# A change to a kernel

A Trainium2 kernel in raw Bass. Each change is traced through the code before it is run; then its result is given, and at the end why.

## The inputs

From the reference program:

~~~python
kernel_name = 'mk_flamingo_gated_d2_seqx_r8_4375a6'
~~~

The reference program's inputs, by name, type and shape:

~~~text
x: float32 [16, 56, 128]
ctx_1024: float32 [16, 1500, 128]
mask_BxS2_bf0: bool [16, 1500]
g_xattn: float32 [2]
g_ffn: float32 [2]
L0_xattn_Wq: float32 [128, 1024]
L0_xattn_Wkv: float32 [128, 2048]
L0_xattn_Wout: float32 [1024, 128]
L0_xattn_bout: float32 [128]
L0_ffn_gate_w: float32 [8, 128]
L0_ffn_gate_b: float32 [8]
L0_ffn_w1: float32 [8, 128, 128]
L0_ffn_b1: float32 [8, 128]
L0_ffn_w2: float32 [8, 128, 128]
L0_ffn_b2: float32 [8, 128]
L0_ffn_w3: float32 [8, 128, 128]
L0_ffn_b3: float32 [8, 128]
L1_xattn_Wq: float32 [128, 128]
L1_xattn_bq: float32 [128]
L1_xattn_Wkv: float32 [128, 256]
L1_xattn_bkv: float32 [256]
L1_xattn_Wout: float32 [128, 128]
L1_xattn_bout: float32 [128]
L1_ffn_P_w: float32 [64, 128]
L1_ffn_U1: float32 [12, 64]
L1_ffn_U2: float32 [12, 64]
L1_ffn_U3: float32 [12, 64]
L1_ffn_W1: float32 [12, 128, 128]
L1_ffn_W2: float32 [12, 128, 128]
L1_ffn_b2: float32 [12, 128]
~~~

## The kernel

This version passes the check below. Parts that the changes do not touch are left out, as marked.

~~~python
from contextlib import ExitStack
import concourse.bass as bass
from concourse import mybir
F32 = mybir.dt.float32
F32R = mybir.dt.float32r
BF16 = mybir.dt.bfloat16
U8 = mybir.dt.uint8
ALU = mybir.AluOpType
ACT = mybir.ActivationFunctionType
AX = mybir.AxisListType.X
P = 128
B, SQ, SK, D = 16, 56, 1500, 128
TOK = B * SQ
NT = TOK // P
HALVES = ((0, 4), (4, 3))
H = 16
DH0 = 64
DH1 = D // H
EPS = 1e-5
BIG = 1e30
KPQ = -(-SK // SQ)
LASTQ = SK - (KPQ - 1) * SQ
QG = 8
NG = SQ // QG
GK = QG * KPQ
CK = GK // 2
UNITS = ((0, 2), (2, 2), (4, 2), (6, 1))
NU = len(UNITS)
SLOTS = 2
AHEAD = 4
KT = 12
SKP = KT * P
HG = 4
GH = H // HG
GROWS = GH * DH1
MASK_ROW = 3 * GROWS
MAX_ROW = MASK_ROW + 1
QCOLS = GH * SQ
PAIRS = H // 2
PQ = 2 * SQ
KC = 3
VH = DH1 + 1
VW = 160
PGROUPS = ((0, 3, 0, 0), (3, 3, 32, 0), (6, 3, 64, 0), (9, 3, 96, 0), (12, 2, 0, 3 * SQ), (14, 2, 32, 3 * SQ))
PBLOCKS = 5
PROWS = (P, P, P, 64, 64)
SCALE1 = float(DH1) ** -0.5
E0, E1 = 8, 12
TOPK1 = 3
PADDR = 64
MIX_TILES = ((0, 1), (2, 3), (4, 5, 6))
MIX = [(t, e4) for tiles in MIX_TILES for e4 in range(E1 // 4) for t in tiles]
def raw(ap):
    return ap.bitcast(F32)
def build(nc, a, out):
    ctx = ExitStack()
    with ctx:
        def sem(name):
            return ctx.enter_context(nc.semaphore(name))
        def sb(name, shape, dt=F32, scope=ctx):
            return scope.enter_context(nc.sbuf_tensor(name, shape, dt))
        bank = [ctx.enter_context(nc.psum_tensor(f"bank{i}", [P, 512], F32)) for i in range(4)]
        wide = [ctx.enter_context(nc.psum_tensor(f"wide{i}", [P, 2, 512], F32)) for i in range(2)]
        PS = [bank[0][:, :], bank[1][:, :], bank[2][:, :], bank[3][:, :],
              wide[0][:, 0, :], wide[0][:, 1, :], wide[1][:, 0, :], wide[1][:, 1, :]]
        x = sb("x", [P, NT, D])
        xn = sb("xn", [P, NT, D])
# ... lines 68 to 96 left out
        G = sb("G", [P, H, D], scope=one)
        M = sb("M", [P, H, D], scope=one)
# ... lines 99 to 141 left out
        V = [sb(f"V{s}", [P, KT, VW], scope=two) for s in range(SLOTS)]
# ... lines 143 to 147 left out
        two.close()
        four = ExitStack()
        f1 = sb("f1", [P, E1, D], scope=four)
        f2 = sb("f2", [P, E1, D], scope=four)
        pwT = sb("pwT", [P, PADDR], scope=four)
        uT = sb("uT", [PADDR, 3 * E1], scope=four)
        fb2 = sb("fb2", [E1, D], scope=four)
        xaT = sb("xaT", [PADDR, TOK], scope=four)
        z = sb("z", [P, NT * 3, E1], scope=four)
        zl = sb("zl", [P, NT * 3, E1], scope=four)
        ez = sb("ez", [P, NT * 3, E1], scope=four)
        sel = sb("sel", [P, NT * 3, E1], scope=four)
        pk = sb("pk", [P, NT * 3, E1], scope=four)
        C = sb("C", [P, NT * 3, E1], scope=four)
        top1 = sb("top1", [P, NT * 3], scope=four)
        top2 = sb("top2", [P, NT * 3], scope=four)
        c3T = sb("c3T", [E1, TOK], scope=four)
        y1 = sb("y1", [P, NT, D], scope=four)
        hg = sb("hg", [P, NT, D], scope=four)
        hT = sb("hT", [P, TOK], scope=four)
        y2 = sb("y2", [P, NT, D], scope=four)
        four.close()
        x_loaded = sem("x_loaded")
        qk_loaded, vo_loaded = sem("qk_loaded"), sem("vo_loaded")
        small_loaded = sem("small_loaded")
        ffn0_loaded = sem("ffn0_loaded")
        ffn1_loaded = sem("ffn1_loaded")
        ctxT_loaded = [sem(f"ctxT_loaded{s}") for s in range(SLOTS)]
        ctxn_loaded = [sem(f"ctxn_loaded{s}") for s in range(SLOTS)]
        v_step = sem("v_step")
        pool_done = sem("pool_done")
        const_done = sem("const_done")
        var_done = sem("var_done")
# ... lines 181 to 204 left out
        k_done, k1_kept, k2_kept = sem("k_done"), sem("k1_kept"), sem("k2_kept")
        v_done, v_kept = sem("v_done"), sem("v_kept")
        kst_loaded = [[sem(f"kst_loaded{s}_{c}") for c in range(KC)] for s in range(SLOTS)]
        qs_done, qm_done = sem("qs_done"), sem("qm_done")
        kones_done, vones_done = sem("kones_done"), sem("vones_done")
        m1_done, m1_kept = sem("m1_done"), sem("m1_kept")
        negm_done, negmT_done = sem("negm_done"), sem("negmT_done")
        c_loaded = [sem(f"c_loaded{s}") for s in range(SLOTS)]
        st_done, exp1_done = sem("st_done"), sem("exp1_done")
        pv_done, pv_bank_free = sem("pv_done"), sem("pv_bank_free")
        sums_done, rden_done, heads_done, oT_done = sem("sums_done"), sem("rden_done"), sem("heads_done"), sem("oT_done")
        xa_done, xa_kept = sem("xa_done"), sem("xa_kept")
        z_done, zsub_done, ez_done = sem("z_done"), sem("zsub_done"), sem("ez_done")
        C_done, c3T_done, c3T_kept = sem("C_done"), sem("c3T_done"), sem("c3T_kept")
        fb_done, fb_kept = sem("fb_done"), sem("fb_kept")
        mix_done, mix_added = sem("mix_done"), sem("mix_added")
        hg_done, hT_done, hT_kept = sem("hg_done"), sem("hT_done"), sem("hT_kept")
        out_done = sem("out_done")
        NUNITS = B * NU
        NTILES = B * KT
        NM = PAIRS * KC
        KDMA = 4
        MIXB = (PS[4], PS[5], PS[6], PS[7], PS[2], PS[3])
        def last_add(m):
            which, n = divmod(m, len(MIX))
            t, e4 = MIX[n]
            tiles = next(tiles for tiles in MIX_TILES if t in tiles)
            before = sum(len(other) for other in MIX_TILES if other[0] < tiles[0])
            return (which * NT + before) * E1 + (4 * e4 + 3) * len(tiles) + tiles.index(t) + 1
        mask_rows = nc.dram_tensor("mask_rows", (B, SKP), F32).ap()
        k12_rows = nc.dram_tensor("k12_rows", (B, P, 2, SKP), F32).ap()
        MB, MB3 = (PS[1], PS[2]), (PS[1], PS[2], PS[0])
        block = ctx.enter_context(nc.Block())
        @block.sync
        def _(sp):
            for name, t in (("wq0", wq0), ("wk0", wk0)):
                sp.dma_start(t[:, :, :], a[name]).then_inc(qk_loaded, 16)
            sp.dma_start(x[:, :, :], a["x"]).then_inc(x_loaded, 16)
            for name, t in (("wv0", wv0), ("wo0", wo0)):
                sp.dma_start(t[:, :, :], a[name]).then_inc(vo_loaded, 16)
            sp.dma_start(ident[:, :], a["ident"]).then_inc(x_loaded, 16)
            sp.dma_start(mask8[:, :], a["mask"]).then_inc(mask_loaded, 16)
            for s in range(SLOTS):
                sp.dma_start(ctxT[s][:, :], a["ctxT"][s]).then_inc(ctxT_loaded[s], 16)
# ... lines 249 to 268 left out
            def stack_keys(b, s, c):
                cols = slice(c * 512, (c + 1) * 512)
                sp.dma_start(raw(kstack[s][MASK_ROW:MASK_ROW + 1, :, cols]),
                             mask_rows[bass.ds(b, 1), cols].unsqueeze(1).to_broadcast([1, HG, 512])).then_inc(kst_loaded[s][c], 16)
                sp.wait_ge(k12_stored[c], (b + 1) * 16)
                for part, src in enumerate((0, 0, 1)):
                    sp.dma_start(raw(kstack[s][part * GROWS:(part + 1) * GROWS, :, cols]),
                                 k12_rows[bass.ds(b, 1), :, src, cols].rearrange("o (g r) n -> r (o g) n", r=GROWS)).then_inc(kst_loaded[s][c], 16)
            def load_max(b, s):
                sp.wait_ge(negmT_done, b + 1)
                dst = qs[s][MAX_ROW:MAX_ROW + 1, :, :, :].rearrange("o g (k h) q -> o (g k) (h q)", k=2)
                for r in range(4):
                    n = min(32, PQ - 32 * r)
                    sp.dma_start(raw(dst[:, :, 32 * r:32 * r + n]), negmT[32 * r:32 * r + PAIRS, 0:n]).then_inc(c_loaded[s], 16)
            sp.wait_ge(mask_stored, 16)
            for s in range(SLOTS):
# ... lines 285 to 290 left out
            def sample(i, s, last):
                b = i * SLOTS + s
                if not (last or (s == 1 and type(b) is int)):
                    sp.wait_ge(v_done, (b + 2) * KC)
                    sp.dma_start(ctxT[1 - s][:, :], a["ctxT"][bass.ds(b + 3, 1)].rearrange("o p n -> (o p) n")).then_inc(ctxT_loaded[1 - s], 16)
                for c in range(KC):
                    if c == 1 and not (last and s == 1):
                        load_max(b + 1, 1 - s)
                    if not last:
                        sp.wait_ge(st_done, b * KT + 4 * (c + 1))
                        stack_keys(b + SLOTS, s, c)
# ... lines 302 to 311 left out
            for n, tiles in enumerate(MIX_TILES):
                sp.wait_ge(x_new, 3 * 2 + n + 1)
                sp.dma_start(out[:, tiles[0]:tiles[-1] + 1, :], x[:, tiles[0]:tiles[-1] + 1, :]).then_inc(out_done, 16)
            sp.wait_ge(out_done, 16 * len(MIX_TILES))
        def keep_v(copy, engine, b, s, c, psum):
            engine.wait_ge(v_done, b * KC + c + 1)
            copy(V[s][:, 4 * c:4 * c + 4, 0:H * VH].rearrange("p t (h e) -> p t h e", e=VH)[:, :, :, 0:DH1],
                 psum.rearrange("p (t h e) -> p t h e", t=4, e=DH1)).then_inc(v_kept, 1)
        @block.gpsimd
        def _(pool):
            for s in range(SLOTS):
                for m, buf in enumerate((qs[s], qm[s])):
                    nc.gpsimd.memset(buf[MASK_ROW:P, :, :, :].bitcast(F32), 0.0).then_inc(pool_done, 1)
                    pool.wait_ge(pool_done, 4 * s + 2 * m + 1)
                    nc.gpsimd.memset(buf[MASK_ROW:MASK_ROW + 1, :, :, :].bitcast(F32), 1.0).then_inc(pool_done, 1)
            for s in range(SLOTS):
                pool.wait_ge(pool_done, 4 * SLOTS + s)
                nc.gpsimd.memset(p0T[s][:, :, :, :], 0.0).then_inc(pool_done, 1)
            pool.wait_ge(pool_done, 5 * SLOTS)
            nc.gpsimd.iota(order_0[:, :, :], [[0, NT], [-1, E0]], base=E0, channel_multiplier=0,
                           allow_small_or_imprecise_dtypes=True).then_inc(order_done, 1)
            nc.gpsimd.iota(order_1[:, :, :], [[0, NT * 3], [-1, E1]], base=E1, channel_multiplier=0,
                           allow_small_or_imprecise_dtypes=True).then_inc(order_done, 1)
            for e in range(2):
                pool.wait_ge(qk_kept[e], H // 2)
            for s in range(SLOTS):
                nc.gpsimd.tensor_copy(qslot[s][:, :], qk[:, s * SQ * H:(s + 1) * SQ * H]).then_inc(qslot_done, 1)
            for e in range(2):
                pool.wait_ge(qk_kept[e], H)
            with pool.Fori(0, B // SLOTS - 1) as i:
                for s in range(SLOTS):
                    b = i * SLOTS + s
                    pool.wait_ge(s0_done, (b + 1) * NU)
                    nc.gpsimd.tensor_copy(qslot[s][:, :], qk[:, bass.ds((b + SLOTS) * (SQ * H), SQ * H)]).then_inc(qslot_done, 1)
            def store_keys(b, c):
                cols = slice(c * 512, (c + 1) * 512)
                pool.wait_ge(k2_kept, b * KC + c + 1)
                pool.dma_start(k12_rows[bass.ds(b, 1), :, :, cols].rearrange("o p k n -> (o p) k n"),
                               raw(k12[:, :, cols])).then_inc(k12_stored[c], 16)
            pool.wait_ge(x_new, 2)
            for s in range(SLOTS):
                nc.gpsimd.memset(kstack[s][MASK_ROW:P, :, :].bitcast(F32), 1.0).then_inc(kones_done, 1)
                pool.wait_ge(kones_done, s + 1)
                nc.gpsimd.memset(V[s][:, :, 0:H * VH].rearrange("p t (h e) -> p t h e", e=VH)[:, :, :, DH1:VH], 1.0).then_inc(vones_done, 1)
                pool.wait_ge(vones_done, 2 * s + 1)
                nc.gpsimd.memset(V[s][:, :, H * VH:VW], 1.0).then_inc(vones_done, 1)
                pool.wait_ge(vones_done, 2 * s + 2)
            for b in range(SLOTS):
                for c in range(KC):
                    store_keys(b, c)
            def expand(dst, b, signal):
                src = q96[:, :, bass.ds(b * SQ, SQ)].bitcast(F32)
                nc.gpsimd.tensor_tensor(dst[0:MASK_ROW, :, :, :], src.unsqueeze(2).to_broadcast([MASK_ROW, HG, GH, SQ]),
                                        own_head[:, :].unsqueeze(1).unsqueeze(3).to_broadcast([MASK_ROW, HG, GH, SQ]),
                                        ALU.mult).then_inc(signal, 1)
            pool.wait_ge(small_loaded, 192)
            pool.wait_ge(q1_kept, HG)
            pool.wait_ge(q2_kept, HG)
            expand(qm[0], 0, qm_done)
            expand(qs[0], 0, qs_done)
            expand(qm[1], 1, qm_done)
            pool.wait_ge(q1_kept, 2 * HG)
            pool.wait_ge(q2_kept, 2 * HG)
            with pool.Fori(0, B // SLOTS - 1) as i:
                for s in range(SLOTS):
                    b = i * SLOTS + s
                    store_keys(b + SLOTS, 0)
                    expand(qs[1 - s], b + 1, qs_done)
                    expand(qm[s], b + SLOTS, qm_done)
                    for c in range(1, KC):
                        store_keys(b + SLOTS, c)
            pool.wait_ge(st_done, (B - SLOTS) * KT)
            expand(qs[1], B - 1, qs_done)
        @block.tensor
        def _(pe):
            def transpose_x(n):
                for j, (t0, nt) in enumerate(HALVES):
                    pe.wait_ge(xn_done, 2 * n + j + 1)
                    for t in range(nt):
                        mm = pe.transpose(PS[4 + j][:, t * P:(t + 1) * P], xn[:, t0 + t, :], ident[:, :])
                    mm.then_inc(xnT_done, 1)
            def add_row(psum, row, n, stop=True):
                return pe.matmul(psum, ones_row[:, :], row, start=False, stop=stop)
            pe.wait_ge(qk_loaded, 32)
            for j in range(4):
                for h in range(4):
                    mm = pe.matmul(PS[j][:, h * D:(h + 1) * D], wq0[:, 4 * j + h, :], wk0[:, 4 * j + h, :], start=True, stop=True)
                mm.then_inc(g_done, 1)
            pe.wait_ge(vo_loaded, 32)
# ... lines 401 to 410 left out
            for n in range(2 * H):
                half, h = divmod(n, H)
                if n >= 4:
                    pe.wait_ge(qk_kept[n % 2], n // 2 - 1)
                pe.matmul(PS[n % 4][:, 0:448], G[:, h, :], xT[:, half * 448:(half + 1) * 448], start=True, stop=True).then_inc(qk_done, 1)
            def scores0(par, u, s):
                first, cnt = UNITS[u]
                for g in range(cnt):
                    grp = first + g
                    i0 = grp * QG
                    kind = 0 if i0 + QG <= LASTQ else (1 if i0 < LASTQ else 2)
                    dst = PS[par][:, g * 256:g * 256 + GK]
                    keys = ctxT[s][:, 0:KPQ * SQ].rearrange("p (t i) -> p i t", i=SQ)[:, i0:i0 + QG, :]
                    pe.matmul(dst, qslot[s][:, i0 * H:(i0 + QG) * H], keys, start=True, stop=False)
                    mm = pe.matmul(dst, pick[:, :], blockm[:, kind, :], start=False, stop=True)
                mm.then_inc(s0_done, 1)
            def transposes0(u, par):
                first, cnt = UNITS[u]
                for g in range(cnt):
                    mm = pe.transpose(PS[2 + par][0:CK, g * P:(g + 1) * P], own[par][:, g, :], ident[:, :])
                mm.then_inc(p0T_done, 1)
            def values0(u, par, s):
                first, cnt = UNITS[u]
                for g in range(cnt):
                    for c in range(2):
                        mm = pe.matmul(PS[4 + 2 * par][:, g * P:(g + 1) * P], ctxn[s][:, 2 * (first + g) + c, :],
                                       p0T[par][:, g, c, :], start=(c == 0), stop=(c == 1))
                mm.then_inc(ac_done, 1)
            def next_sample(s, nxt):
                pe.wait_ge(ctxT_loaded[s], 16 * (nxt + 1))
                pe.wait_ge(qslot_done, nxt * SLOTS + s + 1)
# ... lines 442 to 491 left out
            def width(s):
                return HALVES[s % 2][0] * P, HALVES[s % 2][1] * P
            def layer1(s):
                t0, w = width(s)
                if s >= 2:
                    pe.wait_ge(l1_kept, s - 1)
                pe.matmul(PS[s % 2][:, 0:w], w1[:, s // 2, :], xT[:, t0:t0 + w], start=True, stop=True).then_inc(l1_done, 1)
            def layer2(s):
                t0, w = width(s)
                pe.wait_ge(l1_kept, s + 1)
                if s >= 2:
                    pe.wait_ge(l2_kept, s - 1)
                pe.matmul(PS[2 + s % 2][:, 0:w], w2[:, s // 2, :], h1[s % 2][:, 0:w], start=True, stop=True).then_inc(l2_done, 1)
            def layer3(s):
                t0, w = width(s)
                pe.wait_ge(l2_kept, s + 1)
                if s >= 2:
                    pe.wait_ge(l3_kept, s - 1)
                for t in range(w // P):
                    mm = pe.matmul(PS[4 + s % 2][:, t * P:(t + 1) * P], h2[s % 2][:, t * P:(t + 1) * P], w3[:, s // 2, :], start=True, stop=True)
                mm.then_inc(l3_done, 1)
            def keys(b, s, c, psum):
                if c == 0:
                    if not (type(b) is int and b == 0):
                        pe.wait_ge(v_kept, b * KC)
                else:
                    pe.wait_ge(k2_kept, b * KC + c)
                pe.matmul(psum, wk1[:, :], ctxT[s][:, c * 512:(c + 1) * 512], start=True, stop=True).then_inc(k_done, 1)
            def values(b, s, c, psum):
                if c == 0:
                    pe.wait_ge(k2_kept, (b + 1) * KC)
                else:
                    pe.wait_ge(v_kept, b * KC + c)
                for t in range(4):
                    mm = pe.matmul(psum[:, t * P:(t + 1) * P], ctxT[s][:, (4 * c + t) * P:(4 * c + t + 1) * P], wv1[:, :], start=True, stop=True)
                mm.then_inc(v_done, 1)
            NS = 2 * E0
# ... lines 529 to 563 left out
            PVB = PS[3]
            def maximum(b, s, n, m, first=None):
# ... lines 566 to 578 left out
                pe.matmul(psum[0:PQ, :], q, kstack[s][0:MAX_ROW, pair // 2, c * 512:(c + 1) * 512],
                          start=True, stop=True).then_inc(m1_done, 1)
            def pick_rows(which, j, psum):
                t0, nt = HALVES[j]
                for c in range(PBLOCKS):
                    mm = pe.matmul(psum[:, 0:nt * P], pick_out[0:PROWS[c], which, c, :], pv[0:PROWS[c], c, t0 * P:(t0 + nt) * P],
                                   start=(c == 0), stop=(c == PBLOCKS - 1))
                return mm
            def scores1(s, t):
                for g in range(HG):
                    mm = pe.matmul(wide[t % 2][:, g // 2, (g % 2) * QCOLS:(g % 2 + 1) * QCOLS],
                                   kstack[s][:, g, t * P:(t + 1) * P], qs[s][:, g, :, :], start=True, stop=True)
                mm.then_inc(st_done, 1)
            def values1(s, t):
                p = p1[t % 3][:, :, :].rearrange("p a c -> p (a c)")
                for g, (head, cnt, row, col) in enumerate(PGROUPS):
                    mm = pe.matmul(PVB[row:row + 32, col:col + cnt * SQ], V[s][:, t, VH * head:VH * head + 32],
                                   p[:, head * SQ:(head + cnt) * SQ],
                                   start=(t == 0 and g < 4), stop=(t == KT - 1), skip_group_check=True)
                mm.then_inc(pv_done, 1)
# ... lines 599 to 607 left out
            def body1(i, last):
                for s in range(SLOTS):
                    b = i * SLOTS + s
                    final = last and s == 1
                    for t in range(KT):
# ... lines 613 to 627 left out
                        if not last:
# ... lines 629 to 632 left out
                            if t in (7, 9, 10):
                                values(b + SLOTS, s, (7, 9, 10).index(t), PS[0])
                        if t + 2 == KT and not final:
                            pe.wait_ge(c_loaded[1 - s], 64 * (i + s + 1))
                            pe.wait_ge(qs_done, b + 2)
# ... lines 638 to 650 left out
            pick_rows(0, 1, PS[1]).then_inc(heads_done, 1)
            for j, (t0, nt) in enumerate(HALVES):
                pe.wait_ge(oT_done, j + 1)
                for t in range(nt):
                    dst = PS[2 + j][:, t * P:(t + 1) * P]
                    pe.matmul(dst, oT[:, (t0 + t) * P:(t0 + t + 1) * P], wo1[:, :], start=True, stop=False)
                    mm = add_row(dst, rows[:, D:2 * D], D)
                mm.then_inc(o_done, 1)
            transpose_x(3)
            pe.wait_ge(xT_done, 8)
            pe.wait_ge(ffn1_loaded, 80)
            pe.wait_ge(x_new, 6)
            for j in range(2):
                pe.matmul(PS[2 + j][0:PADDR, 0:448], pwT[:, :], xT[:, j * 448:(j + 1) * 448], start=True, stop=True).then_inc(xa_done, 1)
            pe.wait_ge(xa_kept, 2)
            for t in range(NT):
                mm = pe.matmul(PS[2][:, t * 3 * E1:(t + 1) * 3 * E1], xaT[:, t * P:(t + 1) * P], uT[:, :], start=True, stop=True)
            mm.then_inc(z_done, 1)
            def mixture(which, group, src, w):
                for n, (t, e4) in enumerate(MIX):
                    if t not in MIX_TILES[group]:
                        continue
                    m = which * len(MIX) + n
                    if m >= len(MIXB):
                        pe.wait_ge(mix_added, last_add(m - len(MIXB)))
                    elif m == 4:
                        pe.wait_ge(zsub_done, 1)
                    pe.matmul(MIXB[m % len(MIXB)], src[:, t * P:(t + 1) * P],
                              w[:, 4 * e4:4 * e4 + 4, :].rearrange("p e d -> p (e d)"), start=True, stop=True).then_inc(mix_done, 1)
            def turn_hidden(group):
                tiles = MIX_TILES[group]
                pe.wait_ge(hg_done, group + 1)
                if group >= 2:
                    pe.wait_ge(hT_kept, group - 1)
                for i, t in enumerate(tiles):
                    mm = pe.transpose(PS[group % 2][:, i * P:(i + 1) * P], hg[:, t, :], ident[:, :])
                mm.then_inc(hT_done, 1)
            mixture(0, 0, xT, f1)
            pe.wait_ge(C_done, 1)
            for j, (t0, nt) in enumerate(HALVES):
                for t in range(nt):
                    mm = pe.transpose(PS[j][0:E1, t * P:(t + 1) * P], C[:, 3 * (t0 + t) + 2, :], ident[:, :])
                mm.then_inc(c3T_done, 1)
            pe.wait_ge(c3T_kept, 2)
            for j, (t0, nt) in enumerate(HALVES):
                for t in range(nt):
                    mm = pe.matmul(PS[j][:, t * P:(t + 1) * P], c3T[:, (t0 + t) * P:(t0 + t + 1) * P], fb2[:, :], start=True, stop=True)
                mm.then_inc(fb_done, 1)
            mixture(0, 1, xT, f1)
            mixture(0, 2, xT, f1)
            pe.wait_ge(fb_kept, 2)
            turn_hidden(0)
            turn_hidden(1)
            pe.wait_ge(hT_kept, 1)
            mixture(1, 0, hT, f2)
            turn_hidden(2)
            pe.wait_ge(hT_kept, 3)
            mixture(1, 1, hT, f2)
            mixture(1, 2, hT, f2)
        @block.scalar
        def _(act):
            def norm_parts(n):
                for j, (t0, nt) in enumerate(HALVES):
                    act.wait_ge(var_done, 2 * n + j + 1)
                    nc.scalar.activation(sd[:, t0:t0 + nt], mv[:, t0:t0 + nt, 1], ACT.Sqrt, bias=eps[:, 0:1]).then_inc(sd_done, 1)
                act.wait_ge(xnT_done, 2 * n + 1)
                nc.scalar.copy(xT[:, 0:512], PS[4]).then_inc(xT_done, 1)
            for j in range(4):
                act.wait_ge(g_done, j + 1)
                nc.scalar.mul(G[:, 4 * j:4 * j + 4, :].rearrange("p h d -> p (h d)"), PS[j], DH0 ** -0.5).then_inc(g_kept, 1)
            norm_parts(0)
            act.wait_ge(small_loaded, 192)
            nc.scalar.activation(tg[:, 0:2], gates[:, 0:2], ACT.Tanh).then_inc(ac_bank_free, 1)
            nc.scalar.activation(tg[:, 2:4], gates[:, 2:4], ACT.Tanh).then_inc(ac_bank_free, 1)
            qk_t = qk[:, :].rearrange("p (t h) -> p h t", h=H)
            act.wait_ge(mask_stored, 16)
            for n in range(0, 2 * H, 2):
                half, h = divmod(n, H)
                act.wait_ge(qk_done, n + 1)
                nc.scalar.copy(qk_t[:, h, half * 448:(half + 1) * 448], PS[n % 4][:, 0:448]).then_inc(qk_kept[0], 1)
            def exp0(u, par, n):
                first, cnt = UNITS[u]
                act.wait_ge(max0_done, n + 1)
                for g in range(cnt):
                    ins = nc.scalar.activation(p0[par][:, g, :], PS[par][:, g * 256:g * 256 + GK], ACT.Exp,
                                               bias=nmax0[:, par, g:g + 1], accum_out=psum0[:, par, g:g + 1])
                ins.then_inc(exp0_done, 1)
            def body0(i, last):
                for k in range(SLOTS * NU):
                    n = i * (SLOTS * NU) + k
                    if not (last and k + AHEAD >= SLOTS * NU):
                        act.wait_ge(norm0_done, n + 3)
                        exp0((k + AHEAD) % NU, (k + AHEAD) % 2, n + AHEAD)
                    act.wait_ge(ac_done, n + 1)
                    first, cnt = UNITS[k % NU]
                    start = (i * SLOTS + k // NU) * (SQ * H) + first * P
                    nc.scalar.copy(qk[:, bass.ds(start, cnt * P)], PS[4 + 2 * (k % 2)][:, 0:cnt * P]).then_inc(ac_bank_free, 1)
            exp0(0, 0, 0)
            exp0(1, 1, 1)
            act.wait_ge(norm0_done, 1)
            exp0(2, 0, 2)
            act.wait_ge(norm0_done, 2)
            exp0(3, 1, 3)
            with act.Fori(0, B // SLOTS - 1) as i:
                body0(i, False)
            body0(B // SLOTS - 1, True)
            norm_parts(1)
            act.wait_ge(gate_sub, 1)
            nc.scalar.activation(left[:, :, :], probs[:, :, :], ACT.Exp).then_inc(gate_exp, 1)
            def relu1(s):
                w = HALVES[s % 2][1] * P
                act.wait_ge(l1_done, s + 1)
                if s >= 2:
                    act.wait_ge(l2_done, s - 1)
                nc.scalar.activation(h1[s % 2][:, 0:w], PS[s % 2][:, 0:w], ACT.Relu, bias=b12[:, 0, s // 2:s // 2 + 1]).then_inc(l1_kept, 1)
            def relu2(s):
                w = HALVES[s % 2][1] * P
                act.wait_ge(l2_done, s + 1)
                if s >= 2:
                    act.wait_ge(l3_done, s - 1)
                nc.scalar.activation(h2[s % 2][:, 0:w], PS[2 + s % 2][:, 0:w], ACT.Relu, bias=b12[:, 1, s // 2:s // 2 + 1]).then_inc(l2_kept, 1)
            def keep_k1(b, c, psum):
                act.wait_ge(k_done, b * KC + c + 1)
                if not (type(b) is int and b == 0):
                    act.wait_ge(k12_stored[c], b * 16)
                nc.scalar.activation(k12[:, 0, c * 512:(c + 1) * 512], psum, ACT.Identity, bias=bcol[:, 0:1]).then_inc(k1_kept, 1)
            NS = 2 * E0
# ... lines 778 to 788 left out
            for m in range(2 * HG):
                j, g = divmod(m, HG)
                act.wait_ge(q_done, m + 1)
                nc.scalar.activation(q96[:, g, j * 448:(j + 1) * 448], PS[m % 4][0:MASK_ROW, 0:448], ACT.Identity, bias=bq1[:, g:g + 1]).then_inc(q1_kept, 1)
            def body1(i, last):
                for s in range(SLOTS):
                    b = i * SLOTS + s
                    for t in range(KT):
                        act.wait_ge(st_done, b * KT + t + 1)
                        nc.scalar.activation(p1[t % 3][:, :, :], wide[t % 2][:, :, 0:2 * QCOLS], ACT.Exp, scale=SCALE1).then_inc(exp1_done, 1)
                        if not last and t in (3, 5, 7):
                            keep_k1(b + SLOTS, (t - 3) // 2, PS[0])
                        if not last and t in (9, 11):
                            keep_v(nc.scalar.copy, act, b + SLOTS, s, (t - 9) // 2, PS[0])
            with act.Fori(0, B // SLOTS - 1) as i:
                body1(i, False)
            body1(B // SLOTS - 1, True)
            norm_parts(3)
            for j in range(2):
                act.wait_ge(xa_done, j + 1)
                nc.scalar.copy(xaT[:, j * 448:(j + 1) * 448], PS[2 + j][0:PADDR, 0:448]).then_inc(xa_kept, 1)
            act.wait_ge(zsub_done, 1)
            nc.scalar.activation(ez[:, :, :], zl[:, :, :], ACT.Exp).then_inc(ez_done, 1)
            for j, (t0, nt) in enumerate(HALVES):
                act.wait_ge(c3T_done, j + 1)
                nc.scalar.copy(c3T[:, t0 * P:(t0 + nt) * P], PS[j][0:E1, 0:nt * P]).then_inc(c3T_kept, 1)
            for j, (t0, nt) in enumerate(HALVES):
                act.wait_ge(fb_done, j + 1)
                nc.scalar.copy(y2[:, t0:t0 + nt, :].rearrange("p t d -> p (t d)"), PS[j][:, 0:nt * P]).then_inc(fb_kept, 1)
            for group, tiles in enumerate(MIX_TILES):
                act.wait_ge(mix_added, last_add(MIX.index((tiles[-1], E1 // 4 - 1))))
                part = slice(tiles[0], tiles[-1] + 1)
                nc.scalar.activation(hg[:, part, :], y1[:, part, :], ACT.Gelu).then_inc(hg_done, 1)
                act.wait_ge(hT_done, group + 1)
                nc.scalar.copy(hT[:, tiles[0] * P:(tiles[-1] + 1) * P], PS[group % 2][:, 0:len(tiles) * P]).then_inc(hT_kept, 1)
        @block.vector
        def _(dve):
            steps = [0]
            def link(ins):
                steps[0] += 1
                ins.then_inc(v_step, 1)
                dve.wait_ge(v_step, steps[0])
            def layernorm(n, update=None):
                for j, (t0, nt) in enumerate(HALVES):
                    tiles = range(t0, t0 + nt)
                    if update is not None:
                        update(j).then_inc(x_new, 1)
                        dve.wait_ge(x_new, 2 * n + j - 1)
                    for t in tiles:
                        ins = nc.vector.bn_stats(stats[:, t, :], x[:, t, :])
                    link(ins)
                    for t in tiles:
                        ins = nc.vector.bn_aggr(mv[:, t, :], stats[:, t, :])
                    ins.then_inc(var_done, 1)
                    dve.wait_ge(sd_done, 2 * n + j + 1)
                    link(nc.vector.reciprocal(rstd[:, t0:t0 + nt], sd[:, t0:t0 + nt]))
                    for t in tiles:
                        ins = nc.vector.tensor_scalar(xn[:, t, :], x[:, t, :], mv[:, t, 0:1], rstd[:, t:t + 1], ALU.subtract, ALU.mult)
                    ins.then_inc(xn_done, 1)
            def keep_xT(n):
                dve.wait_ge(xnT_done, 2 * n + 2)
                nc.vector.tensor_copy(xT[:, 512:TOK], PS[5][:, 0:TOK - 512]).then_inc(xT_done, 1)
            def add_gated(src, j, gate):
                t0, nt = HALVES[j]
                part = x[:, t0:t0 + nt, :].rearrange("p t d -> p (t d)")
                return nc.vector.scalar_tensor_tensor(out=part, in0=src, scalar=tg[:, gate:gate + 1], in1=part,
                                                      op0=ALU.mult, op1=ALU.add)
            def bc(ap, n):
                return ap.unsqueeze(2).to_broadcast([P, ap.shape[1], n])
            link(nc.vector.memset(eps[:, :], EPS))
            nc.vector.memset(ones_row[:, :], 1.0)
# ... lines 860 to 877 left out
            def max0(u, par, n):
                cnt = UNITS[u][1]
                dve.wait_ge(s0_done, n + 1)
                nc.vector.tensor_reduce(nmax0[:, par, 0:cnt], PS[par].rearrange("p (g k) -> p g k", g=2)[:, 0:cnt, 0:GK],
                                        AX, ALU.max, negate=True).then_inc(max0_done, 1)
            def norm0(u, par, n):
                cnt = UNITS[u][1]
                dve.wait_ge(exp0_done, n + 1)
                nc.vector.reciprocal(rsum0[:, par, 0:cnt], psum0[:, par, 0:cnt]).then_inc(recip0_done, 1)
                dve.wait_ge(recip0_done, n + 1)
                for c in range(2):
                    half = slice(64 * c, 64 * c + 64)
                    ins = nc.vector.tensor_tensor(own[par][half, 0:cnt, :], p0[par][half, 0:cnt, c * CK:(c + 1) * CK],
                                                  rsum0[half, par, 0:cnt].unsqueeze(2).to_broadcast([64, cnt, CK]), ALU.mult)
                ins.then_inc(norm0_done, 1)
            def keep_p0T(u, par, n):
                cnt = UNITS[u][1]
                dve.wait_ge(p0T_done, n + 1)
                for c in range(2):
                    half = slice(64 * c, 64 * c + 64)
                    ins = nc.vector.tensor_copy(p0T[par][:, 0:cnt, c, half],
                                                PS[2 + par][0:CK, 0:cnt * P].rearrange("p (g q) -> p g q", g=cnt)[:, :, half])
                ins.then_inc(p0T_kept, 1)
            def body0(i, last):
                for k in range(SLOTS * NU):
                    n = i * (SLOTS * NU) + k
                    keep_p0T(k % NU, k % 2, n)
                    if not (last and k + AHEAD >= SLOTS * NU):
                        max0((k + AHEAD) % NU, (k + AHEAD) % 2, n + AHEAD)
                    if not (last and k + 3 >= SLOTS * NU):
                        dve.wait_ge(p0T_done, n + 2)
                        norm0((k + 3) % NU, (k + 3) % 2, n + 3)
# ... lines 910 to 922 left out
            def add_attention0(j):
                dve.wait_ge(o_done, j + 1)
                return add_gated(PS[j][:, 0:HALVES[j][1] * P], j, 0)
# ... lines 926 to 936 left out
            def first_largest(vals, pick_, top, n, order):
                link(nc.vector.tensor_reduce(top, vals, AX, ALU.max))
                link(nc.vector.tensor_tensor(pick_, vals, bc(top, n), ALU.is_equal))
                link(nc.vector.tensor_tensor(pick_, pick_, order, ALU.mult))
                link(nc.vector.tensor_reduce(top, pick_, AX, ALU.max))
                link(nc.vector.tensor_tensor(pick_, pick_, bc(top, n), ALU.is_equal))
# ... lines 943 to 948 left out
            link(nc.vector.tensor_tensor(pick0[:, :, :], pick0[:, :, :], probs[:, :, 1:2].to_broadcast([P, NT, E0]), ALU.mult))
            nc.vector.tensor_tensor(cw[:, :, :], cw[:, :, :], pick0[:, :, :], ALU.add).then_inc(cw_done, 1)
            for j, (t0, nt) in enumerate(HALVES):
                dve.wait_ge(cwT_done, j + 1)
# ... lines 953 to 957 left out
            def keep_k2(b, c, psum):
                dve.wait_ge(k1_kept, b * KC + c + 1)
                cols = slice(c * 512, (c + 1) * 512)
                nc.vector.scalar_tensor_tensor(out=k12[:, 1, cols], in0=psum, scalar=bcol[:, 0:1], in1=k12[:, 0, cols].bitcast(F32),
                                               op0=ALU.add, op1=ALU.subtract).then_inc(k2_kept, 1)
            for s in range(2 * E0):
                t0, nt = HALVES[s % 2]
# ... lines 965 to 980 left out
            def add_experts0(j):
                t0, nt = HALVES[j]
                dve.wait_ge(l3_kept, 2 * E0 - 1 + j)
                return add_gated(acc0[:, t0:t0 + nt, :].rearrange("p t d -> p (t d)"), j, 1)
# ... lines 985 to 988 left out
            for m in range(2 * HG):
# ... lines 990 to 992 left out
                nc.vector.scalar_tensor_tensor(out=part, in0=PS[m % 4][GROWS:2 * GROWS, 0:448], scalar=bq1[GROWS:2 * GROWS, g:g + 1],
                                               in1=part.bitcast(F32), op0=ALU.add, op1=ALU.subtract).then_inc(q2_kept, 1)
            def keep_max(b, m, first=None):
                c, pair = divmod(m, PAIRS)
                dve.wait_ge(m1_done, b * NM + m + 1)
                psum = MB[m % 2] if first is None else MB3[first % 3]
                nc.vector.tensor_reduce(mx3[:, pair, c:c + 1], psum[0:PQ, :], AX, ALU.max).then_inc(m1_kept, 1)
            def turn_max(b):
                dve.wait_ge(m1_kept, (b + 1) * NM)
                nc.vector.tensor_reduce(negm[0:PQ, 0:PAIRS].bitcast(F32R), mx3[:, :, :], AX, ALU.max, negate=True).then_inc(negm_done, 1)
                dve.wait_ge(negm_done, b + 1)
                nc.vector.transpose(negmT[:, :], negm[:, :]).then_inc(negmT_done, 1)
            def keep_pv(b):
                dve.wait_ge(pv_done, (b + 1) * KT)
                toks = bass.ds(b * SQ, SQ)
                nc.vector.tensor_copy(pv[:, 0:3, toks], PS[3][:, 0:3 * SQ].rearrange("p (c q) -> p c q", c=3))
                nc.vector.tensor_copy(pv[0:64, 3:5, toks], PS[3][0:64, 3 * SQ:5 * SQ].rearrange("p (c q) -> p c q", c=2)).then_inc(pv_bank_free, 1)
            def invert_sums(j, psum):
                t0, nt = HALVES[j]
                dve.wait_ge(sums_done, j + 1)
                nc.vector.reciprocal(rden[:, t0 * P:(t0 + nt) * P], psum[:, 0:nt * P]).then_inc(rden_done, 1)
            def divide(j, psum):
                t0, nt = HALVES[j]
                toks = slice(t0 * P, (t0 + nt) * P)
                dve.wait_ge(heads_done, j + 1)
                dve.wait_ge(rden_done, j + 1)
                link(nc.vector.tensor_tensor(oT[:, toks], psum[:, 0:nt * P], rden[:, toks], ALU.mult))
                nc.vector.tensor_scalar(oT[:, toks], oT[:, toks], bcol[:, 1:2], None, ALU.add).then_inc(oT_done, 1)
            for m in range(NM):
                keep_max(0, m, first=m)
# ... lines 1023 to 1025 left out
            def body1(i, last):
                for s in range(SLOTS):
                    b = i * SLOTS + s
                    final = last and s == 1
                    for t in range(KT):
                        for m in (2 * t, 2 * t + 1):
# ... lines 1032 to 1035 left out
                            if m % 2 == 0:
                                if not last and t in (2, 4, 6):
                                    keep_k2(b + SLOTS, (t - 2) // 2, PS[0])
                                if t == KT - 1:
                                    keep_pv(b)
                        if t == KT - 5 and not final:
                            turn_max(b + 1)
                        if final and t == 3:
                            invert_sums(0, PS[0])
                        if final and t == 6:
                            divide(0, PS[0])
                    if not last:
                        keep_v(nc.vector.tensor_copy, dve, b + SLOTS, s, 2, PS[0])
            with dve.Fori(0, B // SLOTS - 1) as i:
# ... lines 1050 to 1053 left out
            def add_attention1(j):
                dve.wait_ge(o_done, 2 + j + 1)
                return add_gated(PS[2 + j][:, 0:HALVES[j][1] * P], j, 2)
            layernorm(3, add_attention1)
            keep_xT(3)
            dve.wait_ge(z_done, 1)
            link(nc.vector.tensor_copy(z[:, :, :].rearrange("p a e -> p (a e)"), PS[2][:, 0:NT * 3 * E1]))
            link(nc.vector.tensor_reduce(top2[:, :], z[:, :, :], AX, ALU.max))
            nc.vector.tensor_tensor(zl[:, :, :], z[:, :, :], bc(top2[:, :], E1), ALU.subtract).then_inc(zsub_done, 1)
            for k in range(TOPK1):
                first_largest(z[:, :, :], pk[:, :, :], top1[:, :], E1, order_1[:, :, :])
                if k == 0:
                    link(nc.vector.tensor_copy(sel[:, :, :], pk[:, :, :]))
                else:
                    link(nc.vector.tensor_tensor(sel[:, :, :], sel[:, :, :], pk[:, :, :], ALU.add))
                if k < TOPK1 - 1:
                    link(nc.vector.scalar_tensor_tensor(out=z[:, :, :], in0=pk[:, :, :], scalar=-BIG, in1=z[:, :, :], op0=ALU.mult, op1=ALU.add))
            dve.wait_ge(ez_done, 1)
            link(nc.vector.tensor_tensor(C[:, :, :], ez[:, :, :], sel[:, :, :], ALU.mult))
            link(nc.vector.tensor_reduce(top1[:, :], C[:, :, :], AX, ALU.add))
            link(nc.vector.reciprocal(top1[:, :], top1[:, :]))
            nc.vector.tensor_tensor(C[:, :, :], C[:, :, :], bc(top1[:, :], E1), ALU.mult).then_inc(C_done, 1)
            dve.wait_ge(C_done, 1)
            def add_experts(which, group, dst):
                tiles = MIX_TILES[group]
                count = (which * NT + tiles[0]) * E1
                for e in range(E1):
                    for i, t in enumerate(tiles):
                        m = which * len(MIX) + MIX.index((t, e // 4))
                        if e % 4 == 0:
                            dve.wait_ge(mix_done, m + 1)
                        coef = C[:, 3 * t + which, e:e + 1]
                        src = MIXB[m % len(MIXB)][:, (e % 4) * D:(e % 4 + 1) * D]
                        if which == 0 and e == 0:
                            ins = nc.vector.tensor_scalar(dst[:, t, :], src, coef, None, ALU.mult)
                        else:
                            if e > 0:
                                dve.wait_ge(mix_added, count - len(tiles) + 1)
                            ins = nc.vector.scalar_tensor_tensor(out=dst[:, t, :], in0=src, scalar=coef, in1=dst[:, t, :],
                                                                 op0=ALU.mult, op1=ALU.add)
                        ins.then_inc(mix_added, 1)
                        count += 1
                return count
            for group in range(len(MIX_TILES)):
                add_experts(0, group, y1)
            dve.wait_ge(fb_kept, 2)
            for group, tiles in enumerate(MIX_TILES):
                dve.wait_ge(mix_added, add_experts(1, group, y2))
                part = slice(tiles[0], tiles[-1] + 1)
                nc.vector.scalar_tensor_tensor(out=x[:, part, :], in0=y2[:, part, :], scalar=tg[:, 3:4], in1=x[:, part, :],
                                               op0=ALU.mult, op1=ALU.add).then_inc(x_new, 1)
def kernel(**inputs):
    import numpy as np
    import concourse.bacc as bacc
    from concourse.bass_utils import run_bass_kernel_spmd
    v = {k: np.asarray(t) for k, t in inputs.items()}
    ctx = v["ctx_1024"]
    ctxT = np.zeros((B, P, SKP), ctx.dtype)
    ctxT[:, :, :SK] = ctx.transpose(0, 2, 1)
    ctxn = np.zeros((B, KPQ * SQ, D), ctx.dtype)
    ctxn[:, :SK] = ctx
    ctxn = ctxn.reshape(B, KPQ, 2 * NG, 4, D).transpose(0, 3, 1, 2, 4).reshape(B, CK, 2 * NG, D)
    pick = np.zeros((QG, QG, H), np.float32)
    block = np.full((QG, 3, QG, KPQ), -BIG, np.float32)
    for i in range(QG):
        pick[i, i] = 1
        for kind, whole in enumerate((QG, LASTQ % QG, 0)):
            block[i, kind, i, :KPQ - (i >= whole)] = 0
    pick_out = np.zeros((P, 2, PBLOCKS, P), np.float32)
# ... lines 1123 to 1128 left out
    def heads(w, transposed):
        w = w.T if transposed else w
        return w.reshape(H, DH0, D).transpose(1, 0, 2)
    wkv0, wkv1 = v["L0_xattn_Wkv"], v["L1_xattn_Wkv"]
    inner = H * DH0
    arrays = {
# ... lines 1135 to 1146 left out
        "wq1": np.tile(v["L1_xattn_Wq"].reshape(D, HG, 1, GROWS), (1, 1, 3, 1)).reshape(D, HG, MASK_ROW),
        "bq1": np.tile(v["L1_xattn_bq"].reshape(HG, GROWS).T, (3, 1)),
        "own_head": np.tile(np.repeat(np.eye(GH, dtype=np.float32), DH1, axis=0), (3, 1)),
# ... lines 1150 to 1169 left out
    aps = {k: nc.dram_tensor(f"in_{k}", t.shape, mybir.dt.from_np(t.dtype), kind="ExternalInput").ap()
           for k, t in arrays.items()}
    out = nc.dram_tensor("out", (TOK, D), F32, kind="ExternalOutput").ap()
# ... lines 1173 to 1176 left out
~~~

## The check

Each version is built for the chip and then run in the instruction-level simulator with its race detector on. The run must end, and the outputs must be finite and agree with the reference within bounds. A version can fail by a data race, a semaphore race, a deadlock, NaN or inf, wrong values, a read of memory that it has not written, or a refusal by the build. The simulator fills memory that was never written with NaN and refuses most reads of bytes that still belong to an earlier tile.

## Change 1, to the kernel above

~~~diff
--- before.py
+++ after.py
@@ -49,7 +49,8 @@
 TOPK1 = 3
 PADDR = 64
 MIX_TILES = ((0, 1), (2, 3), (4, 5, 6))
-MIX = [(t, e4) for tiles in MIX_TILES for e4 in range(E1 // 4) for t in tiles]
+ON_DVE = 8
+MIX = [(t, e4) for tiles in MIX_TILES for e4 in (2, 0, 1) for t in tiles]
 def raw(ap):
     return ap.bitcast(F32)
 def build(nc, a, out):
@@ -162,6 +163,7 @@
         top1 = sb("top1", [P, NT * 3], scope=four)
         top2 = sb("top2", [P, NT * 3], scope=four)
         c3T = sb("c3T", [E1, TOK], scope=four)
+        rest = sb("rest", [P, NT, E1 - ON_DVE, D], scope=four)
         y1 = sb("y1", [P, NT, D], scope=four)
         hg = sb("hg", [P, NT, D], scope=four)
         hT = sb("hT", [P, TOK], scope=four)
@@ -217,7 +219,8 @@
         z_done, zsub_done, ez_done = sem("z_done"), sem("zsub_done"), sem("ez_done")
         C_done, c3T_done, c3T_kept = sem("C_done"), sem("c3T_done"), sem("c3T_kept")
         fb_done, fb_kept = sem("fb_done"), sem("fb_kept")
-        mix_done, mix_added = sem("mix_done"), sem("mix_added")
+        mix_done, mix_added, mix_scaled = sem("mix_done"), sem("mix_added"), sem("mix_scaled")
+        rest_pair, rest_done, y_done = sem("rest_pair"), sem("rest_done"), sem("y_done")
         hg_done, hT_done, hT_kept = sem("hg_done"), sem("hT_done"), sem("hT_kept")
         out_done = sem("out_done")
         NUNITS = B * NU
@@ -229,8 +232,9 @@
             which, n = divmod(m, len(MIX))
             t, e4 = MIX[n]
             tiles = next(tiles for tiles in MIX_TILES if t in tiles)
-            before = sum(len(other) for other in MIX_TILES if other[0] < tiles[0])
-            return (which * NT + before) * E1 + (4 * e4 + 3) * len(tiles) + tiles.index(t) + 1
+            return (which * NT + tiles[0]) * ON_DVE + (4 * e4 + 3) * len(tiles) + tiles.index(t) + 1
+        def last_weighed(which, t):
+            return (which * NT + t + 1) * (E1 - ON_DVE)
         mask_rows = nc.dram_tensor("mask_rows", (B, SKP), F32).ap()
         k12_rows = nc.dram_tensor("k12_rows", (B, P, 2, SKP), F32).ap()
         MB, MB3 = (PS[1], PS[2]), (PS[1], PS[2], PS[0])
@@ -382,6 +386,13 @@
                         store_keys(b + SLOTS, c)
             pool.wait_ge(st_done, (B - SLOTS) * KT)
             expand(qs[1], B - 1, qs_done)
+            for n in range(2 * len(MIX_TILES)):
+                tiles = MIX_TILES[n % 3]
+                part = slice(tiles[0], tiles[-1] + 1)
+                pool.wait_ge(mix_scaled, last_weighed(n // 3, tiles[-1]))
+                nc.gpsimd.tensor_tensor(rest[:, part, 0:2, :], rest[:, part, 0:2, :], rest[:, part, 2:4, :], ALU.add).then_inc(rest_pair, 1)
+                pool.wait_ge(rest_pair, n + 1)
+                nc.gpsimd.tensor_tensor(rest[:, part, 0, :], rest[:, part, 0, :], rest[:, part, 1, :], ALU.add).then_inc(rest_done, 1)
         @block.tensor
         def _(pe):
             def transpose_x(n):
@@ -672,7 +683,11 @@
                         continue
                     m = which * len(MIX) + n
                     if m >= len(MIXB):
-                        pe.wait_ge(mix_added, last_add(m - len(MIXB)))
+                        w_, n_ = divmod(m - len(MIXB), len(MIX))
+                        if MIX[n_][1] == 2:
+                            pe.wait_ge(mix_scaled, last_weighed(w_, MIX[n_][0]))
+                        else:
+                            pe.wait_ge(mix_added, last_add(m - len(MIXB)))
                     elif m == 4:
                         pe.wait_ge(zsub_done, 1)
                     pe.matmul(MIXB[m % len(MIXB)], src[:, t * P:(t + 1) * P],
@@ -699,14 +714,10 @@
             mixture(0, 1, xT, f1)
             mixture(0, 2, xT, f1)
             pe.wait_ge(fb_kept, 2)
-            turn_hidden(0)
-            turn_hidden(1)
-            pe.wait_ge(hT_kept, 1)
-            mixture(1, 0, hT, f2)
-            turn_hidden(2)
-            pe.wait_ge(hT_kept, 3)
-            mixture(1, 1, hT, f2)
-            mixture(1, 2, hT, f2)
+            for group in range(len(MIX_TILES)):
+                turn_hidden(group)
+                pe.wait_ge(hT_kept, group + 1)
+                mixture(1, group, hT, f2)
         @block.scalar
         def _(act):
             def norm_parts(n):
@@ -809,18 +820,40 @@
                 nc.scalar.copy(xaT[:, j * 448:(j + 1) * 448], PS[2 + j][0:PADDR, 0:448]).then_inc(xa_kept, 1)
             act.wait_ge(zsub_done, 1)
             nc.scalar.activation(ez[:, :, :], zl[:, :, :], ACT.Exp).then_inc(ez_done, 1)
+            def weigh(which, group):
+                for t in MIX_TILES[group]:
+                    m = which * len(MIX) + MIX.index((t, 2))
+                    act.wait_ge(mix_done, m + 1)
+                    for e in range(ON_DVE, E1):
+                        nc.scalar.activation(rest[:, t, e - ON_DVE, :], MIXB[m % len(MIXB)][:, (e - ON_DVE) * D:(e - ON_DVE + 1) * D],
+                                             ACT.Copy, scale=C[:, 3 * t + which, e:e + 1]).then_inc(mix_scaled, 1)
+            def gelu(group):
+                act.wait_ge(y_done, group + 1)
+                part = slice(MIX_TILES[group][0], MIX_TILES[group][-1] + 1)
+                nc.scalar.activation(hg[:, part, :], y1[:, part, :], ACT.Gelu).then_inc(hg_done, 1)
+            def keep_hT(group):
+                tiles = MIX_TILES[group]
+                act.wait_ge(hT_done, group + 1)
+                nc.scalar.copy(hT[:, tiles[0] * P:(tiles[-1] + 1) * P], PS[group % 2][:, 0:len(tiles) * P]).then_inc(hT_kept, 1)
+            act.wait_ge(C_done, 1)
+            weigh(0, 0)
             for j, (t0, nt) in enumerate(HALVES):
                 act.wait_ge(c3T_done, j + 1)
                 nc.scalar.copy(c3T[:, t0 * P:(t0 + nt) * P], PS[j][0:E1, 0:nt * P]).then_inc(c3T_kept, 1)
             for j, (t0, nt) in enumerate(HALVES):
                 act.wait_ge(fb_done, j + 1)
                 nc.scalar.copy(y2[:, t0:t0 + nt, :].rearrange("p t d -> p (t d)"), PS[j][:, 0:nt * P]).then_inc(fb_kept, 1)
-            for group, tiles in enumerate(MIX_TILES):
-                act.wait_ge(mix_added, last_add(MIX.index((tiles[-1], E1 // 4 - 1))))
-                part = slice(tiles[0], tiles[-1] + 1)
-                nc.scalar.activation(hg[:, part, :], y1[:, part, :], ACT.Gelu).then_inc(hg_done, 1)
-                act.wait_ge(hT_done, group + 1)
-                nc.scalar.copy(hT[:, tiles[0] * P:(tiles[-1] + 1) * P], PS[group % 2][:, 0:len(tiles) * P]).then_inc(hT_kept, 1)
+            weigh(0, 1)
+            gelu(0)
+            weigh(0, 2)
+            keep_hT(0)
+            gelu(1)
+            weigh(1, 0)
+            keep_hT(1)
+            gelu(2)
+            weigh(1, 1)
+            keep_hT(2)
+            weigh(1, 2)
         @block.vector
         def _(dve):
             steps = [0]
@@ -1076,9 +1109,9 @@
             dve.wait_ge(C_done, 1)
             def add_experts(which, group, dst):
                 tiles = MIX_TILES[group]
-                count = (which * NT + tiles[0]) * E1
-                for e in range(E1):
-                    for i, t in enumerate(tiles):
+                count = (which * NT + tiles[0]) * ON_DVE
+                for e in range(ON_DVE):
+                    for t in tiles:
                         m = which * len(MIX) + MIX.index((t, e // 4))
                         if e % 4 == 0:
                             dve.wait_ge(mix_done, m + 1)
@@ -1093,15 +1126,32 @@
                                                                  op0=ALU.mult, op1=ALU.add)
                         ins.then_inc(mix_added, 1)
                         count += 1
-                return count
-            for group in range(len(MIX_TILES)):
-                add_experts(0, group, y1)
-            dve.wait_ge(fb_kept, 2)
-            for group, tiles in enumerate(MIX_TILES):
-                dve.wait_ge(mix_added, add_experts(1, group, y2))
+            def add_rest(which, group, dst):
+                tiles = MIX_TILES[group]
                 part = slice(tiles[0], tiles[-1] + 1)
+                dve.wait_ge(rest_done, which * len(MIX_TILES) + group + 1)
+                dve.wait_ge(mix_added, last_add(which * len(MIX) + MIX.index((tiles[-1], 1))))
+                nc.vector.tensor_tensor(dst[:, part, :], dst[:, part, :], rest[:, part, 0, :], ALU.add).then_inc(y_done, 1)
+            def update(group):
+                tiles = MIX_TILES[group]
+                part = slice(tiles[0], tiles[-1] + 1)
+                add_rest(1, group, y2)
+                dve.wait_ge(y_done, len(MIX_TILES) + group + 1)
                 nc.vector.scalar_tensor_tensor(out=x[:, part, :], in0=y2[:, part, :], scalar=tg[:, 3:4], in1=x[:, part, :],
                                                op0=ALU.mult, op1=ALU.add).then_inc(x_new, 1)
+            add_experts(0, 0, y1)
+            add_experts(0, 1, y1)
+            add_rest(0, 0, y1)
+            add_experts(0, 2, y1)
+            add_rest(0, 1, y1)
+            dve.wait_ge(fb_kept, 2)
+            add_experts(1, 0, y2)
+            add_rest(0, 2, y1)
+            add_experts(1, 1, y2)
+            update(0)
+            add_experts(1, 2, y2)
+            update(1)
+            update(2)
 def kernel(**inputs):
     import numpy as np
     import concourse.bacc as bacc
~~~

### Trace

1. Diff hunks, in order.
- `MIX` gets block order (2, 0, 1); `ON_DVE = 8`.
- New buffer `rest` [P, 7, 4, 128] in scope `four`, before `y1`.
- New semaphores `mix_scaled`, `rest_pair`, `rest_done`, `y_done`.
- `last_add` counts 8 experts per tile; new `last_weighed`.
- Pool gains six pairs of adds on `rest`.
- PE's bank wait chooses `mix_scaled` or `mix_added`; the layer-two order becomes turn, wait, mixture per group.
- ACT gains `weigh`, and `gelu`/`keep_hT` are interleaved with it.
- DVE adds experts 0..7, then `add_rest` and `update`.

2. Numbering. `MIX` has 21 entries. Group 0 is n=0..5: (0,2),(1,2),(0,0),(1,0),(0,1),(1,1). Group 1 is n=6..11. Group 2 is n=12..20: (4,2),(5,2),(6,2),(4,0),(5,0),(6,0),(4,1),(5,1),(6,1). `mixture` walks n upward and groups run 0,1,2, so `mix_done` reaches m+1 exactly at matmul m; the Trainium skill's TensorE page says matmuls complete in program order.

3. Do the counts match? DVE issues `add_experts` in the order (0,0),(0,1),(0,2),(1,0),(1,1),(1,2), with bases 0, 16, 32, 56, 72, 88. `last_add(2)`: 0+3*2+0+1 = 7, and e=3 tile 0 is the seventh add. `last_add(15)`: 32+9+0+1 = 42, e=3 of tile 4: 32+9+1. `last_add(5)`: 7*2+1+1 = 16, all of group 0. ACT weighs tiles 0..6 and then 0..6, four increments each: `last_weighed(0,0)=4`, `(0,6)=28`, `(1,0)=32`, `(1,6)=56`. Each semaphore has one incrementing engine: `mix_added` and `y_done` DVE, `mix_scaled` ACT, `rest_pair` and `rest_done` Pool. Every wait names one definite increment.

4. Bank reuse. Six banks, m%6. m=6 takes PS[4] from m=0, a block-2 entry: waits `mix_scaled` 4, after all four ACT reads. m=8 takes m=2: `mix_added` 7. m=21 takes m=15: 42. m=27 takes m=21, (0,2) of layer two: 32. m=39 takes m=33, (4,2): (7+5)*4 = 48. Can ACT and DVE meet in one bank? ACT reads only block-2 banks, DVE only block 0 and 1, and a bank changes owner only through such a wait plus `mix_done`. No meeting. For the first trip, m=4 on PS[2] still waits `zsub_done`, after DVE's copy of z; m=5 on PS[3] follows `xa_kept` 2.

5. Deadlock, layer one. PE: m=0..5, `C_done`, transposes, `c3T_kept`, fb, m=6..20. ACT: `weigh(0,0)` needs `mix_done` 2, then c3T copies, fb copies, `weigh(0,1)` needs 8. m=6 and m=7 need 4 and 8 on `mix_scaled`, given by `weigh(0,0)`. DVE's `add_experts(0,1)` needs m up to 11, whose banks need adds of group 0 only. Then `add_rest(0,0)` needs `rest_done` 1, which Pool gives after `mix_scaled` 8. `gelu(0)` gets `y_done` 1. `weigh(0,2)` needs m=12..14: m=12 needs 12 and m=13 needs 16 from `weigh(0,1)`, m=14 an add of group 1. m=18 needs 20, from `weigh(0,2)`. All advance.

6. Layer two. PE `turn_hidden(0)` needs `hg_done` 1; ACT `keep_hT(0)` gives `hT_kept` 1. `gelu(1)` needs `y_done` 2, from DVE after `add_experts(0,2)`, which needs only m up to 20. PE m=21..26 need adds of m=15..20, in `add_experts(0,2)`. `weigh(1,0)` then has its inputs. `keep_hT(1)` needs `turn_hidden(1)`, after `gelu(1)`. `gelu(2)` needs `y_done` 3, behind `add_experts(1,0)`, needing m up to 26, and `rest_done` 3. Neither depends on `weigh(1,1)`. PE m=27..32 take banks of m=21..26: `weigh(1,0)` and `add_experts(1,0)`. `keep_hT(2)` follows `turn_hidden(2)`, which needs `hg_done` 3. m=33..35 need `mix_scaled` 40, 44 from `weigh(1,1)` and an add of m=29; m=39..41 need 48 and 52 from `weigh(1,2)` and an add of m=35. `update(0)` needs `rest_done` 4, after `mix_scaled` 36. No cycle.

7. `rest` is reused by both layers: does ACT overwrite it while Pool or DVE still reads? `weigh(1,0)` writes tiles 0,1 after `gelu(0)` waited `y_done` 1, raised by the DVE add that read `rest[:, part, 0, :]`, which itself waited on Pool's `rest_done`. `weigh(1,1)` follows `gelu(1)` (2), `weigh(1,2)` follows `gelu(2)` (3). Closed for all groups. Pool's second add reads what the first wrote across the whole part: `pool.wait_ge(rest_pair, n + 1)` stands between. Neighbouring n have disjoint tiles; n=3 waits 36, behind the same ACT chain.

8. DVE read-after-write. Within `add_experts`, e=1 tile 0 waits base+1, the previous add of that tile. `add_rest` waits `mix_added` at the group's last add. `update` waits `y_done` 3+group+1 before reading `y2`: increments 1..3 are layer one, 4..6 layer two, and `add_rest(0,2)` precedes `update(0)`. `y2` is first read after `fb_kept` 2. `y1` reaches Gelu through `y_done`. `x_new` still gets three increments for the stores.

9. PS[0]/PS[1]. `turn_hidden(0)` follows `fb_kept` 2; group 2 reuses PS[0] after `hT_kept` 1 at least. `hT` and `hg` column ranges are disjoint by group. The removed waits are replaced by `hT_kept, group + 1`.

10. Legality. `ACT.Copy` with a [P,1] SBUF fp32 scale: the Trainium skill's ScalarE page allows per-partition pointer scale, and copy is in every table set. `C` is written before `C_done`, awaited by ACT. Pool operands are all SBUF, at most three free dimensions. Four more semaphores.

11. Space: `rest` adds 7*4*128*4 = 14336 bytes, making scope `four` about 55 KB, while scope `two`, which it overlays, holds two V of 7680 bytes each and two `kstack` of roughly 24 KB each, plus more. `f1`, `f2`, `pwT`, `uT`, `fb2` precede `rest` and keep their addresses, so the early loads do not move; `y1`, `hg`, `hT`, `y2` shift. Are old users of those bytes finished? ACT's first write follows `C_done`, which DVE raises after the attention results, PE's z and all prior products; Pool's last expand feeds PE through `qs_done`. Allocation lines 68 to 96 and 99 to 147 are partly left out, so exact overlays are not visible.

12. Weighing: arithmetic is the same sum of twelve weighted experts, regrouped. Nothing found fails. The riskiest new access is ACT rewriting `rest` in layer two, closed by `act.wait_ge(y_done, group + 1)` in `gelu`. The remaining doubt is the unseen overlay and the builder's view of the Copy scale. The forecast is a pass.

Verdict before the run: it passes the check (chance of passing: 90 in 100).

### Result

The version passed the check.

## Why change 1 passed

A near version failed with a data race:

~~~text
PsumBankConflict: PSUM bank conflict (core 0): DVE READ(wide0) and the earlier Activation READ(wide0) both use PSUM bank 4, partitions 0-31, and nothing orders them: the earlier instruction is Activation instruction #523 and engine DVE is only synchronized with Activation instructions through #522.
Prior Instruction I-3164 : ACT Activation wait:S[mix_done]>=1 out=[dt.float32@rest_set:[[2688, 128], [1, 128]]] in=[dt.float32@wide0_set+384:[[1024, 128], [1, 128]], 0, dt.float32@C_set+3:[[252, 128], [1, 1]], 0] func=ActivationFunctionType.Copy  update:S[mix_scaled]++1
[cut]
~~~

From that version to this one (the hunks that bear on the fault; 4 others are left out):

~~~diff
--- before.py
+++ after.py
@@ -50,6 +50,6 @@
 PADDR = 64
 MIX_TILES = ((0, 1), (2, 3), (4, 5, 6))
-ON_DVE = [e for e in range(E1) if e % 4 < 3]
-MIX = [(t, e4) for tiles in MIX_TILES for e4 in range(E1 // 4) for t in tiles]
+ON_DVE = 8
+MIX = [(t, e4) for tiles in MIX_TILES for e4 in (2, 0, 1) for t in tiles]
 def raw(ap):
     return ap.bitcast(F32)
@@ -683,6 +684,9 @@
                     m = which * len(MIX) + n
                     if m >= len(MIXB):
-                        pe.wait_ge(mix_added, last_add(m - len(MIXB)))
-                        pe.wait_ge(mix_scaled, m - len(MIXB) + 1)
+                        w_, n_ = divmod(m - len(MIXB), len(MIX))
+                        if MIX[n_][1] == 2:
+                            pe.wait_ge(mix_scaled, last_weighed(w_, MIX[n_][0]))
+                        else:
+                            pe.wait_ge(mix_added, last_add(m - len(MIXB)))
                     elif m == 4:
                         pe.wait_ge(zsub_done, 1)
@@ -818,11 +822,10 @@
             nc.scalar.activation(ez[:, :, :], zl[:, :, :], ACT.Exp).then_inc(ez_done, 1)
             def weigh(which, group):
-                for n, (t, e4) in enumerate(MIX):
-                    if t not in MIX_TILES[group]:
-                        continue
-                    m = which * len(MIX) + n
+                for t in MIX_TILES[group]:
+                    m = which * len(MIX) + MIX.index((t, 2))
                     act.wait_ge(mix_done, m + 1)
-                    nc.scalar.activation(rest[:, t, e4, :], MIXB[m % len(MIXB)][:, 3 * D:4 * D], ACT.Copy,
-                                         scale=C[:, 3 * t + which, 4 * e4 + 3:4 * e4 + 4]).then_inc(mix_scaled, 1)
+                    for e in range(ON_DVE, E1):
+                        nc.scalar.activation(rest[:, t, e - ON_DVE, :], MIXB[m % len(MIXB)][:, (e - ON_DVE) * D:(e - ON_DVE + 1) * D],
+                                             ACT.Copy, scale=C[:, 3 * t + which, e:e + 1]).then_inc(mix_scaled, 1)
             def gelu(group):
                 act.wait_ge(y_done, group + 1)
@@ -1107,6 +1110,6 @@
             def add_experts(which, group, dst):
                 tiles = MIX_TILES[group]
-                count = (which * NT + tiles[0]) * len(ON_DVE)
-                for e in ON_DVE:
+                count = (which * NT + tiles[0]) * ON_DVE
+                for e in range(ON_DVE):
                     for t in tiles:
                         m = which * len(MIX) + MIX.index((t, e // 4))
~~~

The easiest place to break is one PSUM bank read by two engines. The near version's `ON_DVE = [e for e in range(E1) if e % 4 < 3]` split every bank: DVE took the first three experts, and ACT took `MIXB[m % len(MIXB)][:, 3 * D:4 * D]`. Both started after the same `mix_done` and nothing ordered them. The message shows this on bank 4: ACT reads `wide0` at offset 384 after `mix_done>=1`, and DVE reads `wide0` too. It counts read against read, and disjoint columns do not help. The Trainium skill's PSUM page gives the same rule per bank and quadrant.

This version divides by whole blocks. `MIX.index((t, 2))` in `weigh` gives ACT block 2 only, and `for e in range(ON_DVE)` with `e // 4` gives DVE blocks 0 and 1. Each m fills one bank, so each filling has one reader.

A bank changes reader only through PE. For PS[4], m=12 is (4,2), read by ACT, and m=18 is (4,1), read by DVE. PE waits for `mix_scaled` 20 before m=18, and DVE then waits for `mix_done` 19. The branch `if MIX[n_][1] == 2:` picks the semaphore of the engine that read the old filling. The order (2, 0, 1) puts ACT's block first.

The trace in hindsight. The forecast was right. Step 4 decided it: "ACT reads only block-2 banks, DVE only block 0 and 1", with the reuse waits recounted correctly. Two statements are false. Step 5: "whose banks need adds of group 0 only"; m=6 and m=7 wait for `mix_scaled` 4 and 8. Step 6: "m=39..41 need 48 and 52 from `weigh(1,2)` and an add of m=35"; m=35 is (6,2), so m=41 waits for `mix_scaled` 56. Neither creates a cycle. Step 11 rested partly on left-out allocation lines; the pass settles the overlay doubt and the builder's acceptance of the Copy scale, in build and simulator. A chip run is not run.

To carry over. When work on matmul results is split between ScalarE and VectorE, check that each filling of a PSUM bank has, in each quadrant, readers on one engine or an order between them, reads and disjoint columns included. Then check that the matmul refilling the bank waits, directly or through another engine's wait, on the semaphore of the engine that read it.
